# A change to a kernel

A Trainium2 kernel in raw Bass. Each change is traced through the code before it is run; then its result is given, and at the end why.

## The inputs

From the reference program:

~~~python
kernel_name = 'mk_conv_seq_d4_conv_nhwc768_r2_ee526c'
~~~

The reference program's inputs, by name, type and shape:

~~~text
x: float32 [2, 64, 64, 384]
L0_conv_w1: float32 [2, 8, 48, 48]
L0_conv_b1: float32 [2, 8, 48]
L0_conv_w2: float32 [2, 8, 48, 48]
L0_conv_b2: float32 [2, 8, 48]
L1_conv_ln1_g: float32 [384]
L1_conv_ln1_b: float32 [384]
L1_conv_ln2_g: float32 [384]
L1_conv_ln2_b: float32 [384]
L1_conv_w1: float32 [2, 8, 48, 48]
L1_conv_b1: float32 [2, 8, 48]
L1_conv_w2: float32 [2, 8, 48, 48]
L1_conv_b2: float32 [2, 8, 48]
L1_conv_mlp_w1: float32 [384, 1536]
L1_conv_mlp_b1: float32 [1536]
L1_conv_mlp_w2: float32 [1536, 384]
L1_conv_mlp_b2: float32 [384]
L2_conv_w1r: float32 [48, 48]
L2_conv_w1i: float32 [48, 48]
L2_conv_b1: float32 [48, 2]
L2_conv_w2r: float32 [48, 48]
L2_conv_w2i: float32 [48, 48]
L2_conv_b2: float32 [48, 2]
L3_conv_w1: float32 [8, 48, 48, 2]
L3_conv_b1: float32 [8, 48, 2]
L3_conv_w2: float32 [8, 48, 48, 2]
L3_conv_b2: float32 [8, 48, 2]
~~~

## The kernel

This version passes the check below. Parts that the changes do not touch are left out, as marked.

~~~python
from contextlib import ExitStack
import concourse.bass as bass
from concourse import mybir
ALU = mybir.AluOpType
ACT = mybir.ActivationFunctionType
F32 = mybir.dt.float32
F32R = mybir.dt.float32r
P = 128
BATCH, SIDE, CHANNELS = 2, 64, 384
BLOCKS, BLOCK = 8, 48
PAIR = 2 * BLOCK
PAIRS = CHANNELS // PAIR
HALF = SIDE // 2
HIDDEN = 4 * CHANNELS
KC, HC = CHANNELS // P, HIDDEN // P
# ... lines 16 to 18 left out
WPART = 2 * CHANNELS
WPARTS = KC * HIDDEN // WPART
# ... lines 21 to 24 left out
LAYERS = 4
SPAN = BATCH * HALF
CHAN = 8
# ... lines 28 to 45 stand in the diff
W_COLS = BIAS + 1
MINUS = ROWS
READY_SECOND = MINUS + BLOCK
READY_BIAS = READY_SECOND + PAIR
W_ALL = READY_BIAS + 1
W_STEPS = 6
class Layer:
    def __init__(self, index, kh, forward, inverse, act, shrink, norm):
        self.index, self.kh, self.forward, self.inverse = index, kh, forward, inverse
# ... lines 55 to 68 stand in the diff
        return slot, C_D2A if slot < BATCH else C_D2
LAYER = [Layer(0, SIDE, 1.0, 1.0 / SIDE, ACT.Relu, True, False),
         Layer(1, HALF, 1.0 / SIDE, 1.0, ACT.Gelu, False, True),
         Layer(2, SIDE, 1.0 / SIDE, 1.0, ACT.Relu, True, False),
         Layer(3, SIDE, 1.0 / SIDE, 1.0, ACT.Relu, True, False)]
SEGMENTS = [(0, BLOCKS), (BLOCKS, 2 * BLOCKS), (2 * BLOCKS, 4 * BLOCKS)]
UNITS = LAYERS * PAIRS
def layer_of(g):
    return LAYER[g // BLOCKS]
def groups_before(g):
    return sum(LAYER[n // BLOCKS].n for n in range(g))
GROUPS = [(g, t) for g in range(LAYERS * BLOCKS) for t in range(LAYER[g // BLOCKS].n)]
def spread_of(count):
# ... lines 82 to 109 stand in the diff
    return sum(TWINS * (2 if leads(n) else 4) for n in range(g)) + k * (2 if leads(g) else 4)
def z_shared_before(g, k=0):
    return sum(2 * TWINS for n in range(g) if leads(n)) + (2 * k if leads(g) else 0)
# ... lines 113 to 124 left out
def build(nc, x, consts, spectral, lncols, ln1, cols, w1, w2, b2, out):
    with ExitStack() as ctx:
        def sb(name, shape):
            return ctx.enter_context(nc.sbuf_tensor(name, shape, F32))
        def sbr(name, shape):
            return ctx.enter_context(nc.sbuf_tensor(name, shape, F32R))
        def sem(name):
            return ctx.enter_context(nc.semaphore(name))
        after = [nc.dram_tensor(f"after_{n}", (BATCH, SIDE * SIDE, CHANNELS), F32).ap() for n in range(4)]
        layer_in = [x, after[0], after[2], after[3]]
        layer_out = [after[0], after[1], after[3], out]
        const = sb("const", [P, C_COLS])
        lnrow = sb("lnrow", [P, 2, CHANNELS])
        colp = sb("colp", [P, HC + 2 * KC])
        stat = sb("stat", [P, 4, 6])
        mv = sb("mv", [P, SIDE, 2])
        rstd = sb("rstd", [P, SIDE])
        shift = sb("shift", [P, SIDE])
        lncol = sb("lncol", [P, 2, BLOCKS])
# ... lines 144 to 149 stand in the diff
        xs = [sb("xs0", [P, SIDE, PAIR])]
        with ExitStack() as scope:
            def sb(name, shape, dtype=F32):
                return scope.enter_context(nc.sbuf_tensor(name, shape, dtype))
            xs.extend([sb("xs1", [P, SIDE, PAIR]), sb("xs2", [P, SIDE, PAIR])])
            with nc.sbuf_tensor("wraw", [P, WPART], F32) as wraw:
                pass
# ... lines 157 to 167 stand in the diff
            def sb(name, shape, dtype=F32):
                return scope.enter_context(nc.sbuf_tensor(name, shape, dtype))
            om = sb("om", [P, 2, 4, CHANNELS])
# ... lines 171 to 185 left out
            gl = sb("gl", [P, 4, TOKENS], F32R)
            xh = sb("xh", [P, 2, 4, CHANNELS])
            mth[0] = sb("mth0", [P, KC, TOKENS], F32R)
# ... lines 189 to 197 stand in the diff
        x_loaded = [sem(f"x_loaded{n}") for n in range(3)]
        stored = [sem(f"stored{n}") for n in range(3)]
# ... lines 200 to 209 stand in the diff
        xt_ready = sem("xt_ready")
        st_done, mv_ready, rs_step, rstd_ready = sem("st_done"), sem("mv_ready"), sem("rs_step"), sem("rstd_ready")
        wpart_loaded, wpart_high = sem("wpart_loaded"), sem("wpart_high")
        w1_loaded, w1_low = sem("w1_loaded"), sem("w1_low")
        w2_loaded, w2_high, w2_low = sem("w2_loaded"), sem("w2_high"), sem("w2_low")
        m_loaded = [sem("m_loaded0"), sem("m_loaded1")]
        m_stored = [sem("m_stored0"), sem("m_stored1")]
        st2_done, mv2_ready, rs2_step, rstd2_ready = sem("st2_done"), sem("mv2_ready"), sem("rs2_step"), sem("rstd2_ready")
        xh_ready, skip_ready = sem("xh_ready"), sem("skip_ready")
        head_copied, tail_copied = sem("head_copied"), sem("tail_copied")
        turned, mt_ready, mt_high, mt_low = sem("turned"), sem("mt_ready"), sem("mt_high"), sem("mt_low")
        mm1_done, g_ready, g_high, g_low = sem("mm1_done"), sem("g_ready"), sem("g_high"), sem("g_low")
        mm2_done, om_ready = sem("mm2_done"), sem("om_ready")
        def basis(col, width=P):
            return const[:, col:col + width]
# ... lines 225 to 236 stand in the diff
            data = ps[j * SIDE:(j + 1) * SIDE, banks[0]:banks[1] + 1, :]
            return (to.rearrange("p (k b) c -> p k b c", b=BATCH),
                    data.rearrange("p b (c a k) -> p a k b c", a=2, k=HALF)[:, a])
# ... lines 240 to 244 left out
        block = ctx.enter_context(nc.Block())
        @block.sync
        def _(sp):
# ... lines 248 to 355 left out
        def _(pe):
            def f1(g, k):
                L = layer_of(g)
                chunk = CHUNKS * g + 2 * k + 1
                if L.norm and g == BLOCKS:
                    pe.wait_ge(rows_ready, SIDE)
                elif L.norm:
                    pe.wait_ge(xn_ready, chunk - CHUNKS * (BLOCKS + 1) + 1)
                else:
                    pe.wait_ge(xt_ready, chunk + 1 - (CHUNKS * BLOCKS if L.index > 1 else 0))
                free = z_before(g, k - 1 if leads(g) and k == TWINS - 1 else k)
                shared = z_shared_before(g, k - 1 if k == TWINS - 1 else 0)
                if free:
                    pe.wait_ge(z_ready, free)
                if shared:
                    pe.wait_ge(z_shared, shared)
# ... lines 372 to 377 stand in the diff
                        rows = slice(b * SIDE, (b + 1) * SIDE)
                        for j in range(2):
                            mm = pe.matmul(ps[j * SIDE:(j + 1) * SIDE, banks[b], c * SPAN:(c + 1) * SPAN],
                                           xn[rows, slot, first + j, :], const[rows, C_D1:C_D1 + SPAN],
                                           start=True, stop=True)
                mm.then_inc(f1_done, 1)
            def f2(g, t):
                L = layer_of(g)
                if t == 0:
                    pe.wait_ge(z_ready, z_before(g + 1))
                    if leads(g):
                        pe.wait_ge(z_shared, z_shared_before(g + 1))
                    if g == 0:
                        pe.wait_ge(s_second, 16)
                        pe.wait_ge(gap_clear, 1)
                start, size = L.groups[t]
                for n in range(size):
                    slot, col = L.column(start + n)
                    for a in range(2):
                        mm = pe.matmul(ps[a * SIDE:a * SIDE + BLOCK, F2_BANK, n * L.kh:(n + 1) * L.kh],
                                       z[:, g % 2, slot, :], basis(col + a * SIDE, L.kh), start=True, stop=True)
                mm.then_inc(f2_done, 1)
            def m1(g, t):
                L = layer_of(g)
# ... lines 402 to 407 left out
                for rows in (slice(0, SIDE), slice(SIDE, ROWS)):
                    mm = pe.matmul(ps[rows, M1_BANK, 0:width], w[unit % 2][0:MIX, g % 2, rows],
                                   zf[0:MIX, n % 2, 0:width], start=True, stop=True)
                mm.then_inc(m1_done, 1)
            def m2(g, t):
                L = layer_of(g)
                n = groups_before(g) + t
                pe.wait_ge(h_ready, n + 1)
                if n >= 2:
                    pe.wait_ge(u_ready, spread_of(n - 1))
                bank = M2_BANKS[n % 2]
# ... lines 419 to 424 stand in the diff
                        mm = pe.matmul(ps[b * SIDE:(b + 1) * SIDE, bank, p * PAIR:(p + 1) * PAIR],
                                       h[0:ROWS, n % 2, c * SIDE:(c + 1) * SIDE],
                                       mix[0:ROWS, g % 2, col:col + PAIR], start=True, stop=True)
                    mm.then_inc(m2_done, 1)
# ... lines 429 to 431 left out
                for q in range(size // BATCH):
                    for a in range(2):
                        col = READY_SECOND + a * BLOCK
                        mm = pe.matmul(ps[a * SIDE:(a + 1) * SIDE, bank, q * BLOCK:(q + 1) * BLOCK],
# ... lines 436 to 442 stand in the diff
                    if g == 0:
                        pe.wait_ge(s_const, 16)
# ... lines 445 to 474 stand in the diff
                for g in range(first, last):
                    L = layer_of(g)
                    for t in range(L.n):
                        if t:
# ... lines 479 to 521 stand in the diff
                if k >= 2:
                    pe.wait_ge(mt_ready, KC * r + k - 1 + i * (2 * KC))
                for j in range(4):
                    mm = pe.transpose(ps[:, TURN_BANKS[k % 2], j * P:(j + 1) * P],
                                      xh[:, r, j, k * P:(k + 1) * P], ident)
                mm.then_inc(turned, 1)
            def token_mlp():
                def first(r, i, n):
# ... lines 530 to 535 left out
                    for k in range(KC):
                        at = slice(k * HIDDEN + n * P, k * HIDDEN + (n + 1) * P)
                        for m, (a, b) in enumerate([(w1h, mth), (w1h, mtl), (w1l, mth)]):
                            mm = pe.matmul(ps[:, MM1_BANKS[n % 2], :], a[:, at], b[r][:, k, :],
                                           start=k == 0 and m == 0, stop=k == KC - 1 and m == 2)
                    mm.then_inc(mm1_done, 1)
                def second(r, i, n):
# ... lines 543 to 548 left out
                    for j in range(4):
                        part = slice(j * P, (j + 1) * P)
# ... lines 551 to 576 left out
        def _(act):
            def f1(g, k, pieces):
                act.wait_ge(f1_done, TWINS * g + k + 1)
                banks = LEAD_BANKS[k] if leads(g) else F1_BANKS
                for j, a in pieces:
                    to, data = spectrum_piece(g, k, j, a, banks)
                    act.activation(to, data, ACT.Copy, scale=layer_of(g).forward).then_inc(z_ready, 1)
# ... lines 584 to 591 left out
            def f2(g, t):
                L = layer_of(g)
                n = groups_before(g) + t
                act.wait_ge(f2_done, n + 1)
                width = L.groups[t][1] * L.kh
                to, data = zf[0:MIX, n % 2, 0:width], ps[0:MIX, F2_BANK, 0:width]
                if not L.norm:
                    act.activation(to, data, ACT.Copy).then_inc(zf_ready, 1)
                    return
                block = g - BLOCKS
                if g == BLOCKS and t == 0:
                    act.wait_ge(s_wts, 48)
                    act.wait_ge(col_ready, 1)
                done = act.activation(to, data, ACT.Identity, scale=lncol[0:MIX, 0, block:block + 1])
                if t:
                    done.then_inc(zf_ready, 1)
                else:
                    done.then_inc(zf_part, 1)
                    act.wait_ge(zf_part, block + 1)
                    step = slice(0, BATCH * L.kh, L.kh)
                    act.activation(zf[0:BLOCK, n % 2, step], ps[0:BLOCK, F2_BANK, step], ACT.Identity,
                                   scale=lncol[0:BLOCK, 0, block:block + 1],
                                   bias=lncol[0:BLOCK, 1, block:block + 1]).then_inc(zf_ready, 1)
            def m1(g, t):
                L = layer_of(g)
# ... lines 617 to 621 left out
            def m2(g, t):
                L = layer_of(g)
                act.wait_ge(m2_done, groups_before(g) + t + 1)
                bank = M2_BANKS[(groups_before(g) + t) % 2]
# ... lines 626 to 641 stand in the diff
            def spectral(first, last):
                if LAYER[first // BLOCKS].norm:
                    for r in range(SIDE):
# ... lines 645 to 647 left out
                for g in range(first, last):
                    L = layer_of(g)
                    for t in range(L.n):
                        late = at_slot(L.f1_at, t - 1) if g + 1 < last else []
# ... lines 652 to 657 stand in the diff
                            m1(g, t - 1)
# ... lines 659 to 682 stand in the diff
                            m2(g - 1, L.n - 1)
                        if g == 1 and 1 <= t <= WPARTS:
                            split(t - 1)
                g = last - 1
                m1(g, layer_of(g).n - 1)
# ... lines 688 to 694 stand in the diff
                act.wait_ge(turned, KC * r + k + 1 + i * (2 * KC))
                act.activation(mt[:, k, :], ps[:, TURN_BANKS[k % 2], :], ACT.Identity,
                               scale=colp[:, HC + k:HC + k + 1],
                               bias=colp[:, HC + KC + k:HC + KC + k + 1]).then_inc(mt_ready, 1)
            def token_mlp():
                def first(r, i, n):
# ... lines 701 to 705 left out
                    act.activation(gh[:, n % 4, :], g[:, n % 2, :], ACT.Copy).then_inc(g_high, 1)
# ... lines 707 to 711 left out
                def body(i, last):
                    tile(0, i, (1, i))
                    tile(1, i, None if last else (0, i + 1))
# ... lines 715 to 721 stand in the diff
                for n in range(HC // 2):
                    split_second(n)
# ... lines 724 to 736 left out
        def _(dve):
            def f1(g, k):
                dve.wait_ge(f1_done, TWINS * g + k + 1)
                for j, a in PIECES[2:4]:
                    to, data = spectrum_piece(g, k, j, a, LEAD_BANKS[k])
                    dve.tensor_scalar(to, data, layer_of(g).forward, None, ALU.mult).then_inc(z_shared, 1)
            def m2(g, t):
                L = layer_of(g)
                dve.wait_ge(m2_done, groups_before(g) + t + 1)
# ... lines 746 to 751 stand in the diff
                        dve.wait_ge(u_ready, spread_of(groups_before(g) + t))
                    dve.tensor_scalar(part, data, LAMBDA, -LAMBDA, ALU.min, ALU.max).then_inc(clamped, 1)
# ... lines 754 to 799 stand in the diff
                if n == CHUNKS:
                    dve.wait_ge(mv_ready, SIDE)
                    dve.wait_ge(rstd_ready, ROWCHUNKS)
                    dve.wait_ge(x_loaded[buffer_of(unit)], LOADS * (uses_before(unit) + 1))
                if k == 0 and g % 2 == 0:
                    dve.wait_ge(x_loaded[buffer_of(unit)], LOADS * (uses_before(unit) + 1))
                dve.wait_ge(sum_ready, n - RING + 1)
                to = xn[:, n % RING]
                mean = mv[:, :, 0].unsqueeze(1).to_broadcast([P, CHAN, SIDE])
                dve.tensor_tensor(to, channels(g, k), mean, ALU.subtract).then_inc(centred, 1)
                dve.wait_ge(centred, n - CHUNKS + 1)
                dve.tensor_tensor(to, to, rstd[:, :].unsqueeze(1).to_broadcast([P, CHAN, SIDE]),
                                  ALU.mult).then_inc(xn_ready, 1)
            def split_first(n):
# ... lines 814 to 818 left out
                dve.tensor_tensor(low, raw, high, ALU.subtract).then_inc(w1_low, 1)
            def spectral(first, last):
                norm = LAYER[first // BLOCKS].norm
                for k in range(TWINS):
                    f1(first, k)
                if norm:
                    for n in range(CHUNKS, CHUNKS + AHEAD):
                        centre(n)
# ... lines 827 to 861 stand in the diff
                    normalise(0, 0)
            def statistics(r, i):
                dve.wait_ge(m_loaded[r], 16 * BATCH + i * (16 * BATCH))
                for j in range(4):
                    dve.bn_stats(stat[:, j, :], xm[:, r, j, :]).then_inc(st2_done, 1)
                dve.wait_ge(st2_done, 4 * (r + 1) + i * 8)
                dve.tensor_copy(counts[:, :], stat[:, :, 0])
                for j in range(4):
                    dve.bn_aggr(mv2[:, r, j, :], stat[:, j, :]).then_inc(mv2_ready, 1)
# ... lines 871 to 927 left out
        def _(pool):
# ... lines 929 to 1009 left out
                    if g == 1:
                        weights(1)
# ... lines 1012 to 1020 stand in the diff
            spectral(*SEGMENTS[1])
            weights(2 * PAIRS + 1)
# ... lines 1023 to 1025 left out
def host_constants():
    import numpy as np
    n, f = np.arange(SIDE), 2 * np.pi / SIDE
    half = np.arange(HALF)
    col = np.stack([np.cos(f * np.outer(n, half)), -np.sin(f * np.outer(n, half))], 1)
    col[:, 1, 0] = (-1.0) ** n
# ... lines 1032 to 1039 stand in the diff
    d2a, d2b = np.block([[c, -s], [o, o]]), np.block([[o, o], [c, -s]])
    d5 = np.block([[c, s], [-s, c]])
    d5h = np.concatenate([d5[0:HALF], d5[SIDE:SIDE + HALF], np.zeros((SIDE, P))], 0)
# ... lines 1043 to 1049 left out
def pack_spectral(w1, b1, w2, b2, one):
    import numpy as np
    t = np.zeros((BLOCKS, P, W_COLS), np.float32)
    for row in range(2):
        rows = slice(row * SIDE, row * SIDE + BLOCK)
        for to in range(2):
# ... lines 1056 to 1064 left out
    for row in range(2):
# ... lines 1066 to 1103 left out
~~~

## The check

Each version is built for the chip and then run in the instruction-level simulator with its race detector on. The run must end, and the outputs must be finite and agree with the reference within bounds. A version can fail by a data race, a semaphore race, a deadlock, NaN or inf, wrong values, a read of memory that it has not written, or a refusal by the build. The simulator fills memory that was never written with NaN and refuses most reads of bytes that still belong to an earlier tile.

## Change 1, to the kernel above

~~~diff
--- before.py
+++ after.py
@@ -28,18 +28,22 @@
 CHUNKS = BLOCK // CHAN
 TWINS = CHUNKS // 2
 PIECES = ((0, 0), (0, 1), (1, 1), (1, 0))
+BURST_ROWS, BURST_PART = 32, 16
+BURSTS = SIDE // BURST_ROWS
 ROWCHUNK = 8
 ROWCHUNKS = SIDE // ROWCHUNK
 PARTS = 4
 PART_ROWS = SIDE // PARTS
 COLS = 8
 RING = CHUNKS
-AHEAD = 3
+AHEAD = 2
 STATS = PAIRS + 1
 SIGNS = 5
 C_D1 = 0
 C_D2, C_D2A, C_D2B, C_SIGN = [SPAN + P * n for n in range(4)]
-C_ID, C_D5, C_D5H, C_D6, C_COLS = [C_SIGN + SIGNS + P * n for n in range(5)]
+C_ID, C_D5, C_D5H, C_D6 = [C_SIGN + SIGNS + P * n for n in range(4)]
+C_COLS = C_D6 + 2 * SIDE
+TWO = BLOCK // 2
 ROWS = ONE_ROW + 1
 MIX = SIDE + BLOCK
 SECOND, BIAS = ROWS, ROWS + PAIR
@@ -55,14 +59,14 @@
         self.act, self.shrink, self.norm = act, shrink, norm
         self.full = kh == SIDE
         self.spread = 2 * BATCH if self.full else BATCH
-        self.first_rows = 1 if self.full else 0
+        self.first_burst = 1 if self.full else 0
         sizes = [6, 8, 8, 8, 8, 8, 8, 6, 6] if self.full else [16] * 4
         starts = [sum(sizes[:n]) for n in range(len(sizes))]
         self.groups = list(zip(starts, sizes))
         self.n = len(sizes)
-        self.f1_at = [0, 3, 6] if self.full else [0, 1, 2]
-        self.centre_at = [0, 0, 1, 2, 2, 3]
-        self.f5_at = [2, 3, 4, 5, 6, 7] if self.full else [1, 1, 2, 2, 3, 3]
+        self.f1_at = [2, 4, 6] if self.full else [1, 2, 3]
+        self.centre_at = [0, 1, 1, 2, 3, 3]
+        self.f5_at = [2, 3, 4, 5, 6, 6] if self.full else [1, 1, 2, 2, 3, 3]
     def column(self, slot):
         if slot >= SPAN:
             return slot - SPAN, C_D2B
@@ -82,28 +86,21 @@
     return sum(layer_of(g).spread for g, _ in GROUPS[:count])
 def imag_of(count):
     return sum(BATCH for g, _ in GROUPS[:count] if layer_of(g).norm)
-def drains(g, k):
-    last = [b for _, b in SEGMENTS if g < b][0]
-    return g == last - 1 or g == last - 2 and k >= layer_of(g).first_rows
-ROW_CHUNKS = [(g, k) for g in range(LAYERS * BLOCKS) for k in range(ROWCHUNKS)]
-def row_bank(g, k):
-    return 1 if drains(g, k) and k % 2 else 0
-def rows_to_clear(g, k):
-    n = ROWCHUNKS * g + k
-    earlier = [m for m in range(n) if row_bank(*ROW_CHUNKS[m]) == row_bank(g, k)]
-    return earlier[-1] + 1 if earlier else 0
+def segment_of(g):
+    return [segment for segment in SEGMENTS if segment[0] <= g][-1]
+def full_before(g):
+    return sum(layer_of(n).full for n in range(g))
 def shrunk_before(g):
     return sum(LAYER[n // BLOCKS].n for n in range(g) if LAYER[n // BLOCKS].shrink)
 def buffer_of(unit):
     return unit % 3 if unit < 2 * PAIRS else (unit - 2 * PAIRS) % 3
 def uses_before(unit):
     return sum(buffer_of(n) == buffer_of(unit) for n in range(unit))
-def rows_at(g, t):
+def bursts_at(g, t):
     if not layer_of(g).full:
-        return [(g - 2, 2 * t), (g - 2, 2 * t + 1)]
-    if t == layer_of(g).n - 1:
-        return [(g - 1, 0)]
-    return [(g - 2, t + 1)] if t < ROWCHUNKS - 1 else []
+        return [(g - 2, r) for r in range(BURSTS)] if t == 0 else []
+    return {1: [(g - 2, 1)], layer_of(g).n - 1: [(g - 1, 0)]}.get(t, [])
+STATS_AT = {0: (0, 1), 2: (2,), 3: (3,), 4: (4,), 5: (5,), 6: (6,), 7: (7,)}
 def leads(g):
     return any(g == first for first, _ in SEGMENTS)
 def z_before(g, k=0):
@@ -144,6 +141,7 @@
         mv2 = sb("mv2", [P, 2, 4, 2])
         rstd2 = sb("rstd2", [P, 2, 4])
         power = sb("power", [P, 1])
+        turned_last = sb("turned_last", [P, 2, BLOCK])
         eps = sb("eps", [P, 1])
         counts = sb("counts", [P, 4])
         w1h = sbr("w1h", [P, KC * HIDDEN])
@@ -157,11 +155,12 @@
             st = sb("st", [P, SIDE, STATS, 6])
             xn = sb("xn", [P, RING, CHAN, SIDE])
             z = sb("z", [P, 2, SPAN, BLOCK])
-            u = sb("u", [P, 2, BLOCK, SPAN + BATCH])
+            u = sb("u", [P, 2, BATCH, TWO, 2, HALF])
+            last = sb("last", [P, 2, BATCH, BLOCK])
             zf = sb("zf", [P, 2, COLS * SIDE])
             h = sb("h", [P, 2, COLS * SIDE])
             clamp = sb("clamp", [P, COLS * BLOCK])
-            v = sb("v", [P, 2, SIDE, BLOCK])
+            v = sb("v", [P, 2, BATCH, SIDE, TWO])
             wstage = sb("wstage", [P, 2, 2, W_COLS])
             w = [sb(f"w{n}", [P, 2, W_ALL]) for n in range(2)]
         with ExitStack() as scope:
@@ -189,9 +188,9 @@
             mtl[0] = sb("mtl0", [P, KC, TOKENS], F32R)
             gh = sb("gh", [P, 4, TOKENS], F32R)
         ps = ctx.enter_context(nc.psum_tensor("ps", [P, 8, 512], F32))
-        F1_BANKS, M2_BANKS, F6_BANKS = (0, 1), (4, 7), (6, 0)
-        F2_BANK, M1_BANK, F5_BANK = 2, 3, 5
-        LAST_BANKS = (F5_BANK, M1_BANK)
+        F1_BANKS, M2_BANKS, F5_BANKS = (0, 1), (4, 7), (5, 6)
+        F2_BANK, M1_BANK = 2, 3
+        BURST_BANKS, LAST_BURST_BANKS = (*F1_BANKS, *F5_BANKS), (M1_BANK, *M2_BANKS, F1_BANKS[0])
         LEAD_BANKS = (F1_BANKS, (6, 7), F1_BANKS)
         TURN_BANKS, MM1_BANKS, MM2_BANKS = (6, 7), (4, 5), (0, 1, 2, 3)
         s_first, s_second, s_const, s_wts = sem("s_first"), sem("s_second"), sem("s_const"), sem("s_wts")
@@ -200,10 +199,11 @@
         x_first = sem("x_first")
         w_loaded, w_ready = [sem("w_loaded0"), sem("w_loaded1")], sem("w_ready")
         f1_done, f2_done, m1_done, m2_done = sem("f1_done"), sem("f2_done"), sem("m1_done"), sem("m2_done")
-        f5_done, f6_done = sem("f5_done"), sem("f6_done")
+        f5_done, f6_half, f6_done = sem("f5_done"), sem("f6_half"), sem("f6_done")
         z_ready, zf_ready, h_ready = sem("z_ready"), sem("zf_ready"), sem("h_ready")
         clamped, u_ready, v_ready = sem("clamped"), sem("u_ready"), sem("v_ready")
-        res_ready, gap_clear, u_clear = sem("res_ready"), sem("gap_clear"), sem("u_clear")
+        res_ready, gap_clear = sem("res_ready"), sem("gap_clear")
+        last_ready, last_done, last_kept, v_whole = sem("last_ready"), sem("last_done"), sem("last_kept"), sem("v_whole")
         u_imag, z_shared = sem("u_imag"), sem("z_shared")
         centred, xn_ready, rows_ready, sum_ready = sem("centred"), sem("xn_ready"), sem("rows_ready"), sem("sum_ready")
         gained, zf_part, u_part, col_ready = sem("gained"), sem("zf_part"), sem("u_part"), sem("col_ready")
@@ -225,12 +225,25 @@
         ident = basis(C_ID)
         LOADS = 16 * BATCH * PARTS
         TURN_AT = 8
+        LAST_AT, LAST_SLOT, LAST_MOVES = COLS * BLOCK, 2, 16 * 2 * BATCH
         def image(a, b, first, rows, unit):
             i = unit % PAIRS
             return a[b].rearrange("(h w) c -> w h c", w=SIDE)[:, first:first + rows, i * PAIR:(i + 1) * PAIR]
-        def residual(g, first, rows):
-            n = g % 2
-            return xs[buffer_of(g // 2)][:, first:first + rows, n * BLOCK:(n + 1) * BLOCK]
+        def residual(g, first, half):
+            channel = g % 2 * BLOCK + half * TWO
+            return xs[buffer_of(g // 2)][:, first:first + BURST_PART, channel:channel + TWO]
+        def modes(g, rows, b, start, size):
+            return u[rows, g % 2, b].rearrange("p t j k -> p j t k")[:, :, :, start // BATCH:min(start + size, SPAN) // BATCH]
+        def inverse_bank(g, k):
+            if g + 1 < segment_of(g)[1]:
+                return F5_BANKS[k % 2]
+            return (M1_BANK, M2_BANKS[groups_before(g + 1) % 2])[k % 2]
+        def last_bank(g):
+            if g + 1 < segment_of(g)[1]:
+                return M2_BANKS[(groups_before(g + 1) + LAST_SLOT) % 2]
+            return M2_BANKS[(groups_before(g + 1) - 1) % 2]
+        def burst_banks(g, r):
+            return LAST_BURST_BANKS if r and g + 1 == segment_of(g)[1] else BURST_BANKS
         def spectrum_piece(g, k, j, a, banks):
             first = 2 * k * CHAN + j
             to = z[a * SIDE:(a + 1) * SIDE, g % 2, :, first:first + 2 * CHAN - 1:2]
@@ -372,6 +385,8 @@
                 banks = LEAD_BANKS[k] if leads(g) else F1_BANKS
                 if leads(g) and g and k == 1:
                     pe.wait_ge(res_ready, ROWCHUNKS * g)
+                if k == 0 and g - 3 >= segment_of(g)[0]:
+                    pe.wait_ge(res_ready, ROWCHUNKS * (g - 3) + 6)
                 for c in range(CHAN):
                     slot, first = (chunk - 1 + c // (CHAN // 2)) % RING, c % (CHAN // 2) * 2
                     for b in range(BATCH):
@@ -419,6 +434,8 @@
                 mix = w[g // 2 % 2]
                 start, size = L.groups[t]
                 if L.full:
+                    if t == LAST_SLOT and g > segment_of(g)[0]:
+                        f5_last(g - 1)
                     for c in range(size):
                         p, b = c // BATCH, c % BATCH
                         col = READY_SECOND if start + c < SPAN else MINUS
@@ -436,7 +453,16 @@
                                        h[0:ROWS, n % 2, q * SIDE:(q + 1) * SIDE],
                                        mix[0:ROWS, g % 2, col:col + BLOCK], start=True, stop=True)
                 mm.then_inc(m2_done, 1)
-            def f5(g, k, bank=F5_BANK, reuse=1):
+            def f5_last(g):
+                pe.wait_ge(last_ready, 2 * BATCH * full_before(g + 1))
+                bank = last_bank(g)
+                if g + 1 == segment_of(g)[1]:
+                    pe.wait_ge(u_ready, spread_of(groups_before(g + 1)))
+                for b in range(BATCH):
+                    mm = pe.matmul(ps[b * SIDE:(b + 1) * SIDE, bank, LAST_AT:LAST_AT + BLOCK],
+                                   basis(C_D5 + SIDE, SIDE), last[:, g % 2, b, :], start=True, stop=True)
+                mm.then_inc(last_done, 1)
+            def f5(g, k):
                 L = layer_of(g)
                 n = CHUNKS * g + k
                 if k == 0:
@@ -445,30 +471,48 @@
                     pe.wait_ge(u_ready, spread_of(groups_before(g + 1)))
                     if L.norm:
                         pe.wait_ge(u_imag, imag_of(groups_before(g + 1)))
-                    if L.norm and g % BLOCKS < 2:
-                        pe.wait_ge(u_clear, 2)
-                if n >= reuse:
-                    pe.wait_ge(v_ready, n + 1 - reuse)
+                if k < 2 and g - 1 >= segment_of(g)[0] and g + 1 < segment_of(g)[1]:
+                    pe.wait_ge(res_ready, ROWCHUNKS * (g - 1) + 7 + k)
+                if n >= 2:
+                    pe.wait_ge(v_ready, n - 1)
+                b, bank = k // TWINS, inverse_bank(g, k)
                 for c in range(CHAN):
+                    first = k % TWINS * CHAN + c
                     for a in range(2):
                         mm = pe.matmul(ps[a * SIDE:(a + 1) * SIDE, bank, c * SIDE:(c + 1) * SIDE],
-                                       u[:, g % 2, k * CHAN + c, BATCH * a:BATCH * a + SPAN],
+                                       u[:, g % 2, b, first].rearrange("p j k -> p (j k)"),
                                        basis((C_D5 if L.full else C_D5H) + a * SIDE, SIDE),
                                        start=True, stop=True)
                 mm.then_inc(f5_done, 1)
-            def f6(g, k):
-                n = ROWCHUNKS * g + k
-                if k == 0:
+            def f6(g, r):
+                first, last = segment_of(g)
+                column = C_D6 if layer_of(g).full else C_D6 + SIDE
+                if r == 0:
                     pe.wait_ge(v_ready, CHUNKS * (g + 1))
-                clear = rows_to_clear(g, k)
-                if clear:
-                    pe.wait_ge(res_ready, clear)
-                rows = slice(k * ROWCHUNK, (k + 1) * ROWCHUNK)
-                for a in range(2):
-                    mm = pe.matmul(ps[a * SIDE:(a + 1) * SIDE, F6_BANKS[row_bank(g, k)], 0:ROWCHUNK * BLOCK],
-                                   basis(C_D6 + a * SIDE, SIDE), v[:, g % 2, rows, :].rearrange("p h c -> p (h c)"),
-                                   start=True, stop=True)
-                mm.then_inc(f6_done, 1)
+                    if layer_of(g).full:
+                        pe.wait_ge(v_whole, LAST_MOVES * full_before(g + 1))
+                    if g + 1 == last:
+                        pe.wait_ge(res_ready, ROWCHUNKS * g)
+                    elif layer_of(g).full:
+                        pe.wait_ge(z_ready, z_before(min(g + 3, last)))
+                elif g + 1 == last:
+                    pe.wait_ge(res_ready, ROWCHUNKS * g + 1)
+                else:
+                    pe.wait_ge(res_ready, ROWCHUNKS * g + 4)
+                for step in range(2):
+                    if step:
+                        pe.wait_ge(f6_half, BURSTS * g + r + 1)
+                    for n, bank in enumerate(burst_banks(g, r)):
+                        part, half = n // 2, n % 2
+                        a = part ^ step
+                        quadrant = slice((2 * a + half) * HALF, (2 * a + half + 1) * HALF)
+                        rows = slice(r * BURST_ROWS + part * BURST_PART, r * BURST_ROWS + (part + 1) * BURST_PART)
+                        for b in range(BATCH):
+                            mm = pe.matmul(ps[b * SIDE:(b + 1) * SIDE, bank, 0:BURST_PART * TWO],
+                                           const[quadrant, column:column + SIDE],
+                                           v[quadrant, g % 2, b, rows, :].rearrange("p h c -> p (h c)"),
+                                           start=step == 0, stop=step == 1)
+                    mm.then_inc(f6_done if step else f6_half, 1)
             def spectral(first, last):
                 for k in range(TWINS):
                     f1(first, k)
@@ -479,43 +523,38 @@
                             m1(g, t - 1)
                         elif g > first:
                             m1(g - 1, layer_of(g - 1).n - 1)
-                        rows = [r for r in rows_at(g, t) if r[0] >= first]
+                        bursts = [r for r in bursts_at(g, t) if r[0] >= first]
                         ahead = at_slot(L.f1_at, t) if g + 1 < last else []
                         behind = at_slot(L.f5_at, t) if g > first else []
                         if not L.full:
-                            for r in rows[0:1]:
-                                f6(*r)
-                        f2(g, t)
-                        if L.full:
-                            for r in rows:
-                                f6(*r)
                             for k in ahead:
                                 f1(g + 1, k)
-                        for k in behind[0:1]:
-                            f5(g - 1, k)
-                        if not L.full:
-                            for r in rows[1:]:
-                                f6(*r)
+                        f2(g, t)
+                        for r in bursts[0:1]:
+                            f6(*r)
+                        if L.full:
                             for k in ahead:
                                 f1(g + 1, k)
-                        for k in behind[1:]:
+                        for k in behind:
                             f5(g - 1, k)
                         if t:
                             m2(g, t - 1)
                         elif g > first:
                             m2(g - 1, layer_of(g - 1).n - 1)
+                        for r in bursts[1:]:
+                            f6(*r)
                 g = last - 1
                 m1(g, layer_of(g).n - 1)
-                for k in range(L.first_rows, 4):
-                    f6(g - 1, k)
+                f6(g - 1, L.first_burst)
                 m2(g, layer_of(g).n - 1)
-                f6(g - 1, 4)
+                for r in range(L.first_burst + 1, BURSTS):
+                    f6(g - 1, r)
                 for k in range(CHUNKS):
-                    if k < 3:
-                        f6(g - 1, 5 + k)
-                    f5(g, k, LAST_BANKS[k % 2], 2)
-                for k in range(ROWCHUNKS):
-                    f6(g, k)
+                    f5(g, k)
+                    if k == 1 and L.full:
+                        f5_last(g)
+                for r in range(BURSTS):
+                    f6(g, r)
             def turn(r, i, k):
                 if k == 0:
                     pe.wait_ge(xh_ready, 4 * (r + 1) + i * 8)
@@ -626,16 +665,25 @@
                 start, size = L.groups[t]
                 for b in range(BATCH):
                     part = slice(SIDE + b * HALF, SIDE + (b + 1) * HALF)
-                    act.activation(u[HALF:SIDE, g % 2, :, start + b:start + size:BATCH],
-                                   ps[part, bank, 0:size // BATCH * BLOCK].rearrange("p (s c) -> p c s", c=BLOCK),
+                    act.activation(modes(g, slice(HALF, SIDE), b, start, size),
+                                   ps[part, bank, 0:size // BATCH * BLOCK].rearrange("p (s j t) -> p j t s", j=2, t=TWO),
                                    ACT.Copy).then_inc(u_imag, 1)
-            def f5(g, k, bank=F5_BANK):
+            def f5(g, k):
                 act.wait_ge(f5_done, CHUNKS * g + k + 1)
                 if k == 0 and g >= 2:
-                    act.wait_ge(f6_done, ROWCHUNKS * (g - 1))
-                act.activation(v[:, g % 2, :, k * CHAN:(k + 1) * CHAN],
-                               ps[:, bank, :].rearrange("p (c h) -> p h c", h=SIDE), ACT.Copy,
+                    act.wait_ge(f6_done, BURSTS * (g - 1))
+                first = k % TWINS * CHAN
+                act.activation(v[:, g % 2, k // TWINS, :, first:first + CHAN],
+                               ps[:, inverse_bank(g, k), :].rearrange("p (c h) -> p h c", h=SIDE), ACT.Copy,
                                scale=layer_of(g).inverse).then_inc(v_ready, 1)
+            def place_last(g):
+                act.wait_ge(v_ready, CHUNKS * (g + 1))
+                act.wait_ge(last_kept, full_before(g + 1))
+                for b in range(BATCH):
+                    for j in range(2):
+                        row = SIDE + j * HALF
+                        act.dma_start(v[row:row + 1, g % 2, b], turned_last[b * SIDE:(b + 1) * SIDE, g % 2, j * TWO:(j + 1) * TWO]
+                                      ).then_inc(v_whole, 16)
             def split(m):
                 act.wait_ge(wpart_loaded, 16 * (m + 1))
                 act.activation(w1h[:, m * WPART:(m + 1) * WPART], wraw[:, :], ACT.Copy).then_inc(wpart_high, 1)
@@ -652,6 +700,8 @@
                         ahead = at_slot(L.f1_at, t) if g + 1 < last else []
                         behind = at_slot(L.f5_at, t) if g > first else []
                         if L.full:
+                            if t == L.f5_at[-1] + 1 and g > first:
+                                place_last(g - 1)
                             for k in late:
                                 f1(g + 1, k, PIECES[2:3])
                         if t:
@@ -659,24 +709,19 @@
                         elif g > first:
                             m1(g - 1, layer_of(g - 1).n - 1)
                         if not L.full:
-                            for k in late:
-                                f1(g + 1, k, PIECES[2:4])
+                            for k in ahead:
+                                f1(g + 1, k, PIECES[0:2])
                         f2(g, t)
                         if L.full:
                             for k in late:
                                 f1(g + 1, k, PIECES[3:4])
                             for k in ahead:
                                 f1(g + 1, k, PIECES[0:2])
-                        for k in behind[0:1]:
+                        else:
+                            for k in ahead:
+                                f1(g + 1, k, PIECES[2:4])
+                        for k in behind:
                             f5(g - 1, k)
-                        if not L.full:
-                            for k in ahead:
-                                f1(g + 1, k, PIECES[0:1])
-                        for k in behind[1:]:
-                            f5(g - 1, k)
-                        if not L.full:
-                            for k in ahead:
-                                f1(g + 1, k, PIECES[1:2])
                         if L.norm and t:
                             m2(g, t - 1)
                         elif L.norm and g > first:
@@ -688,7 +733,9 @@
                 if layer_of(g).norm:
                     m2(g, layer_of(g).n - 1)
                 for k in range(CHUNKS):
-                    f5(g, k, LAST_BANKS[k % 2])
+                    f5(g, k)
+                if layer_of(g).full:
+                    place_last(g)
             def turn(r, i, k):
                 if r == 0 and k == 0 and first_of(i):
                     act.wait_ge(s_wts, 48)
@@ -715,7 +762,7 @@
                 def split_second(n):
                     at = slice(n * CHANNELS, (n + 1) * CHANNELS)
                     act.activation(w2h[:, at], w2raw[:, at], ACT.Copy).then_inc(w2_high, 1)
-                act.wait_ge(res_ready, ROWCHUNKS * (2 * BLOCKS - 1) + 1)
+                act.wait_ge(res_ready, ROWCHUNKS * (2 * BLOCKS - 1) + 2)
                 act.activation(xm[:, 0, :, CHANNELS - PAIR:], xs[buffer_of(2 * PAIRS - 1)][:, 0:4, :],
                                ACT.Copy).then_inc(head_copied, 1)
                 act.wait_ge(w2_loaded, 16)
@@ -746,6 +793,8 @@
                 bank = M2_BANKS[(groups_before(g) + t) % 2]
                 start, size = L.groups[t]
                 if L.full:
+                    if t == LAST_SLOT and g > segment_of(g)[0]:
+                        f5_last(g - 1)
                     pairs = size // BATCH
                     part, data = clamp[:, 0:pairs * PAIR], ps[:, bank, 0:pairs * PAIR]
                     if groups_before(g) + t:
@@ -754,46 +803,57 @@
                     dve.wait_ge(clamped, shrunk_before(g) + t + 1)
                     for b, a in ((0, 0), (0, 1), (1, 1), (1, 0)):
                         mine, to = slice(b * SIDE, (b + 1) * SIDE), slice(a * SIDE, (a + 1) * SIDE)
-                        whole, limited = (d[mine].rearrange("p (s a c) -> p a c s", a=2, c=BLOCK)[:, a]
+                        if start + size > SPAN:
+                            whole, limited = (d[mine, (pairs - 1) * PAIR + a * BLOCK:][:, 0:BLOCK] for d in (ps[:, bank, 0:pairs * PAIR], clamp[:, 0:pairs * PAIR]))
+                            dve.tensor_tensor(last[to, g % 2, b, :], whole, limited, ALU.subtract).then_inc(last_ready, 1)
+                        kept = (min(start + size, SPAN) - start) // BATCH
+                        whole, limited = (d[mine].rearrange("p (s a j t) -> p a j t s", a=2, j=2, t=TWO)[:, a, :, :, 0:kept]
                                           for d in (data, part))
-                        dve.tensor_tensor(u[to, g % 2, :, start + b:start + size:BATCH], whole, limited,
-                                          ALU.subtract).then_inc(u_ready, 1)
+                        dve.tensor_tensor(modes(g, to, b, start, size), whole, limited, ALU.subtract).then_inc(u_ready, 1)
                     return
                 for b in range(BATCH):
                     data = ps[b * HALF:(b + 1) * HALF, bank, 0:size // BATCH * BLOCK]
-                    dve.tensor_copy(u[0:HALF, g % 2, :, start + b:start + size:BATCH],
-                                    data.rearrange("p (s c) -> p c s", c=BLOCK)).then_inc(u_ready if t else u_part, 1)
+                    dve.tensor_copy(modes(g, slice(0, HALF), b, start, size),
+                                    data.rearrange("p (s j t) -> p j t s", j=2, t=TWO)).then_inc(u_ready if t else u_part, 1)
                 if t == 0:
                     block = g - BLOCKS
                     if block == 0:
                         dve.wait_ge(s_wts, 48)
                     dve.wait_ge(u_part, BATCH * (block + 1))
-                    mean = u[0:1, g % 2, :, 0:BATCH]
-                    offset = lnrow[0:1, 1, block * BLOCK:(block + 1) * BLOCK].unsqueeze(2).to_broadcast([1, BLOCK, BATCH])
-                    dve.scalar_tensor_tensor(mean, offset, float(SIDE), mean, ALU.mult, ALU.add).then_inc(u_ready, BATCH)
-            def f6(g, k):
-                n = ROWCHUNKS * g + k
-                L = layer_of(g)
-                if L.norm and k == 0:
+                    offset = lnrow[0:1, 1, block * BLOCK:(block + 1) * BLOCK].rearrange("p (j t) -> p j t", j=2)
+                    for b in range(BATCH):
+                        mean = u[0:1, g % 2, b, :, :, 0].rearrange("p t j -> p j t")
+                        dve.scalar_tensor_tensor(mean, offset, float(SIDE), mean, ALU.mult, ALU.add).then_inc(u_ready, 1)
+            def f5_last(g):
+                dve.wait_ge(last_done, full_before(g + 1))
+                if full_before(g) >= 2:
+                    dve.wait_ge(v_whole, LAST_MOVES * (full_before(g) - 1))
+                dve.tensor_scalar(turned_last[:, g % 2, :], ps[:, last_bank(g), LAST_AT:LAST_AT + BLOCK], layer_of(g).inverse, None,
+                                  ALU.mult).then_inc(last_kept, 1)
+            def f6(g, r):
+                if layer_of(g).norm and r == 0:
                     dve.wait_ge(sum_ready, CHUNKS * (g - BLOCKS + 1))
-                dve.wait_ge(f6_done, n + 1)
-                to = residual(g, k * ROWCHUNK, ROWCHUNK)
-                dve.tensor_tensor(to, ps[:, F6_BANKS[row_bank(g, k)], 0:ROWCHUNK * BLOCK].rearrange("p (h c) -> p h c", c=BLOCK),
-                                  to, ALU.add).then_inc(res_ready, 1)
+                dve.wait_ge(f6_done, BURSTS * g + r + 1)
+                for n, bank in enumerate(burst_banks(g, r)):
+                    to = residual(g, r * BURST_ROWS + n // 2 * BURST_PART, n % 2)
+                    dve.tensor_tensor(to, ps[:, bank, 0:BURST_PART * TWO].rearrange("p (h c) -> p h c", c=TWO),
+                                      to, ALU.add).then_inc(res_ready, 1)
+            def row_statistics(g, k):
                 last = g >= BLOCKS - 2
-                if L.index == 0 and (g % 2 or last):
-                    dve.wait_ge(res_ready, n + 1)
-                    if g == 1 and k == 0:
-                        dve.wait_ge(wpart_high, WPARTS)
+                if g % 2 == 0 and not last:
+                    return
+                dve.wait_ge(res_ready, ROWCHUNKS * g + 2 * (k // 2 + 1))
+                if g == 1 and k == 0:
+                    dve.wait_ge(wpart_high, WPARTS)
+                for r in range(k * ROWCHUNK, (k + 1) * ROWCHUNK):
+                    data = xs[buffer_of(g // 2)][:, r, :]
+                    if last:
+                        data = data[:, g % 2 * BLOCK:(g % 2 + 1) * BLOCK]
+                    dve.bn_stats(st[:, r, g - PAIRS + 1 if last else g // 2, :], data).then_inc(st_done, 1)
+                if g == BLOCKS - 1:
+                    dve.wait_ge(st_done, (STATS - 1) * SIDE + (k + 1) * ROWCHUNK)
                     for r in range(k * ROWCHUNK, (k + 1) * ROWCHUNK):
-                        data = xs[buffer_of(g // 2)][:, r, :]
-                        if last:
-                            data = data[:, g % 2 * BLOCK:(g % 2 + 1) * BLOCK]
-                        dve.bn_stats(st[:, r, g - PAIRS + 1 if last else g // 2, :], data).then_inc(st_done, 1)
-                    if g == BLOCKS - 1:
-                        dve.wait_ge(st_done, (STATS - 1) * SIDE + (k + 1) * ROWCHUNK)
-                        for r in range(k * ROWCHUNK, (k + 1) * ROWCHUNK):
-                            dve.bn_aggr(mv[:, r, :], st[:, r].rearrange("p a b -> p (a b)")).then_inc(mv_ready, 1)
+                        dve.bn_aggr(mv[:, r, :], st[:, r].rearrange("p a b -> p (a b)")).then_inc(mv_ready, 1)
             def centre(n):
                 g, k = BLOCKS + n // CHUNKS, n % CHUNKS
                 unit = g // 2
@@ -827,35 +887,43 @@
                 for g in range(first, last):
                     L = layer_of(g)
                     for t in range(L.n):
-                        rows = [r for r in rows_at(g, t) if r[0] >= first]
+                        bursts = [r for r in bursts_at(g, t) if r[0] >= first]
                         ahead = [CHUNKS * (g + 1 - first) + k + AHEAD for k in at_slot(L.centre_at, t)] if norm else []
                         ahead = [n for n in ahead if n < CHUNKS * (last - first)]
-                        for r in rows[0:1]:
+                        for n in ahead:
+                            centre(n)
+                        for r in bursts[0:1]:
                             f6(*r)
-                        for n in ahead[0:1]:
-                            centre(n)
-                        for r in rows[1:]:
-                            f6(*r)
-                        for n in ahead[1:]:
-                            centre(n)
+                        if L.index == 0 and g - 2 >= first:
+                            for k in STATS_AT.get(t, ()):
+                                row_statistics(g - 2, k)
                         if t:
                             m2(g, t - 1)
                         elif g > first:
                             m2(g - 1, layer_of(g - 1).n - 1)
+                        for r in bursts[1:]:
+                            f6(*r)
                         if norm:
                             n = 2 * (L.n * (g - last + 2) + t) - L.n
                             if 0 <= n < HC:
                                 split_first(n)
                                 split_first(n + 1)
                 g = last - 1
-                for k in range(L.first_rows, 4):
-                    f6(g - 1, k)
+                if norm:
+                    f6(g - 1, 0)
                 m2(g, layer_of(g).n - 1)
-                for k in range(4, ROWCHUNKS):
-                    f6(g - 1, k)
-                for k in range(ROWCHUNKS):
-                    f6(g, k)
-                    if norm and k == 2:
+                f6(g - 1, BURSTS - 1)
+                if L.full:
+                    f5_last(g)
+                if L.index == 0:
+                    for k in range(ROWCHUNKS):
+                        row_statistics(g - 1, k)
+                for r in range(BURSTS):
+                    f6(g, r)
+                    if L.index == 0:
+                        for k in range(r * ROWCHUNKS // BURSTS, (r + 1) * ROWCHUNKS // BURSTS):
+                            row_statistics(g, k)
+                    if norm and r == 0:
                         dve.wait_ge(head_copied, 1)
                         statistics(0, 0)
                 if norm:
@@ -1012,9 +1080,6 @@
             spectral(*SEGMENTS[0])
             pool.wait_ge(s_wts, 48)
             pool.tensor_scalar(lncol[:, 1, :], lncol[:, 1, :], float(SIDE), None, ALU.mult).then_inc(col_ready, 1)
-            pool.wait_ge(f5_done, CHUNKS * BLOCKS)
-            for n in range(2):
-                pool.memset(u[0:SIDE, n, :, SPAN:], 0.0).then_inc(u_clear, 1)
             for k in range(ROWCHUNKS):
                 root(k)
             weights(PAIRS + 1)
@@ -1032,8 +1097,9 @@
     d1 = np.tile(col.reshape(SIDE, SPAN), (BATCH, 1))
     inv = 2 * col.transpose(1, 2, 0)
     inv[:, 0] /= 2
-    inv[1] = np.roll(inv[1], -1, 0)
-    d6 = np.einsum("akw,bd->akbdw", inv, np.eye(BATCH)).reshape(P, P)
+    cut = inv.copy()
+    cut[1, 0] = 0
+    d6 = np.concatenate([np.repeat(t[:, None], 2, 1).reshape(P, SIDE) for t in (inv, cut)], 1)
     c, s = np.cos(f * np.outer(n, n)), np.sin(f * np.outer(n, n))
     o = np.zeros((SIDE, SIDE))
     d2 = np.block([[c, -s], [s, c]])
~~~

### Trace

1. Hunks in order.
 - Constants: BURSTS = 2, AHEAD 3→2, D6 becomes two 64-column tables, TWO = 24.
 - Layer: new f1_at, centre_at, f5_at, first_burst.
 - Helpers: `bursts_at`, `full_before`, STATS_AT.
 - SBUF: `turned_last` added, `u` and `v` reshaped, `last` added.
 - Banks: F5 takes (5,6), bursts take (0,1,5,6) or (3,4,7,0).
 - Semaphores: f6_half, last_ready, last_done, last_kept, v_whole added; u_clear removed.
 - PE: f1 wait, f5_last, f5, and a two-step f6 with K=32.
 - ACT: f5 layout, place_last DMAs, slot order, and the head copy waits for +2.
 - DVE: m2 split with `last`, f5_last, f6, row_statistics, centre order.
 - Pool: memset removed. Host: d6.

2. Space. Old `u` is 2·48·66·4 = 25344 B. New `u` is 2·2·24·2·32·4 = 24576 B and `last` is 768 B, together 25344 B. `v` stays at 24576 B. Only `turned_last` adds 384 B. The first scope:
 - const 3860, lnrow 3072, small tensors 1376, turned_last 384 and w1h 18432 give 27124.
 - Three xs add 73728, giving 100852.
 - st 7680, xn 12288, z 24576, u+last 25344, zf+h 8192, clamp 1536, v 24576, wstage 3360 and w 4128 (taking ONE_ROW = 112, whose line is left out) add 111680.
 - The total is 212532 B against about 208 KiB. It fits by about 300 B, less a little padding. The second scope's list is partly left out.

3. Does the new mode layout agree between producer and consumer? DVE m2 reads PSUM as (s a j t) and writes `modes`, p j t k. PE f5 takes `u[:, g % 2, b, first]` as (j k), so its output partition is a·64+j·32+k. ACT writes `v[..., k // TWINS, :, first:]` with first = 0, 8, 16. f6 uses quadrant 2a+half, and d6 repeats each 32-row table twice at a·64+half·32+k. These agree.

4. The mode at slots 64 and 65. The old f5 for a=1 read slots 2..65 with columns C_D5+SIDE, and inv[1] was rolled. The new f5_last uses `basis(C_D5 + SIDE, SIDE)` on `last`, and inv[1,0] meets rows 64 and 96. place_last puts channel half j into row SIDE+j·32, so the arithmetic is unchanged. For the norm layer, `cut` zeroes row 0 of the second half. The removed memset cleared only slots ≥64, which no longer exist, and its wait u_clear goes with it. Rows 64..127 of `u` in that layer hold finite data from segment 0, against zeros in d5h.

5. Counts for `last`. Starts are 0,6,14,...,54,60. Only start 60, size 6 exceeds 64, giving 4 last_ready, which is 2·BATCH. kept = 2, pairs-1 = 2. u_ready still gets 4. In norm t=0, two single increments replace one of BATCH, so the total is still 2.

6. M2 bank with f5_last in columns 384..431. At m2(g,2) PE has waited `u_ready, spread_of(n - 1)`, so that bank's readers are gone. DVE waits m2_done for that same slot before reading, so PE has left the bank. The next PE write there, m2(g,4), waits for u_ready of slot 2, issued on DVE after the read, and DVE is a strict FIFO. In the tail, last_bank is the other M2 bank from inverse_bank; for g=7, 72%2=0 gives bank 4 for f5 and bank 7 for last. Disjoint.

7. f6 row tiles. The Trainium skill's PSUM page warns that different row tiles must not write one bank at once. Step 0 gives banks 0,1,5,6 the quadrants 0,1,2,3. Step 1 gives 2,3,0,1, after `pe.wait_ge(f6_half, BURSTS * g + r + 1)`. Calls run in ascending (g,r): norm t=0 does both, and the tail does g-1 and then g. Both b writes start their own quadrants, then accumulate with start=False. 16·24 = 384 columns fit in one bank.

8. Burst bank reuse, full layer, middle g.
 - f6(g-2,1) at t=1 waits res 8(g-2)+4.
 - f1(g+1,0) at t=2 waits 8(g-2)+6, when banks 0 and 1 are read.
 - f5(g-1,0/1) wait +7 and +8, when banks 5 and 6 are read.
 - f6(g-1,0) at t=8 waits all v_ready, and z_ready for f1(g+1), whose last pieces ACT does at t=7.
 
 No overlap remains. In the norm layer f6(g-2,0) has no z wait of its own, but f2(g,0) just before it waits z_before(g+1). That closes it.

9. Tail banks. f6(last-2,·) follows f5(last-2,k<2), which waited for the whole previous burst. f6(7,0) waits res 56. f6(7,1) on (3,4,7,0) waits 57, so bank 0 is read. Banks 3 and 4 are closed by v_ready 48. Bank 7 is closed by v_whole, which follows last_kept. For g=15 nothing is in `last`, and f5 waited on u_ready and u_imag. f1(8,1) waits res 64 for banks 6 and 7; f1(8,0) follows rows_ready, which comes from statistics behind those reads.

10. v_whole. Four DMAs of 16 make 64 per group, equal to LAST_MOVES. Could the next group's increments meet this group's wait? place_last(g+1) waits v_ready of f5(g+1), issued on PE after f6(g,0), which waited `v_whole`. So no two groups' moves are in flight together. ACT waits v_ready before a move overwrites rows 64/96, and f5(g+2) waits f6_done. turned_last reuse waits LAST_MOVES·(full_before-1), which is the right group. The source [64,24] and destination [1,64,24] have equal element counts in equal order. The shapes differ by a unit dim, and the Trainium skill does not say whether a builder accepts that.

11. Deadlock by slot. ACT place_last at t=7 needs f5(g-1,5) at t=6 and DVE m2(g,2) at t=3, both earlier. PE f6 at t=8 needs those. DVE f6 at t=8 precedes m2(g,7), as on PE. In the full tail, PE f6(6,1) needs res 52, which DVE gave at t=8. In the norm tail both engines run f6(14,0), m2, f6(14,1).

12. centre with AHEAD=2. Iteration 8 runs n=8; 9,10; 11; 12,13. f1(9,0/1/2) need counts 2,4,6 at t=1,2,3, all present. centre(12) needs the sum for chunk 6, whose f1 is at t=1. The line raising sum_ready is left out.

13. Statistics and stores. Each 16 rows end at 2 more res_ready, so k//2+1 is right and 16-row parts keep their old counts. Groups 1,3,5,6,7 give 320 st_done. The head copy needs rows 0..3 of both halves, hence +2. In `row_statistics` and PE `f6` the local `last` never touches the buffer; `f5_last` and DVE m2 see the tensor.

14. Legality. m2's tensor_tensor has three free dims (j,t,k), matching the three 3-D patterns. K=32 operands share one quadrant, and start partitions are 0/32/64/96.

15. No fault was found. The riskiest new access is the place_last DMA into rows 64 and 96 of `v`, closed by `pe.wait_ge(v_whole, LAST_MOVES * full_before(g + 1))`. Residual risks are the unit-dim DMA shape and the tight space. The forecast is a pass.

Verdict before the run: it passes the check (chance of passing: 82 in 100).

### Result

The version passed the check. It also gave the right result on a Trainium2 chip.

## Why change 1 passed

A near version failed with a data race:

~~~text
PsumBankConflict: PSUM bank conflict (core 0): PE WRITE(ps) and the earlier PE WRITE(ps) both use PSUM bank 0, partitions 0-31, and nothing orders them: the earlier instruction is PE instruction #805 and engine PE is only synchronized with PE instructions through #782. PSUM collision: two Tensor Engine matmuls from different row tiles (stationary operands at SBUF partitions 0 and 64, tiling mode 32x64) write the same PSUM bank quadrant (partitions 0-63 and 0-63) without ordering. The PE array runs different row tiles of one tiling mode concurrently; on trn2 this is NRT error 1004 (PSUM_COLLISION) at 4 or more fp32 columns per matmul and silently wrong sums at 1-2 columns.
[cut]
~~~

From that version to this one:

~~~diff
--- before.py
+++ after.py
@@ -200,5 +200,5 @@
         w_loaded, w_ready = [sem("w_loaded0"), sem("w_loaded1")], sem("w_ready")
         f1_done, f2_done, m1_done, m2_done = sem("f1_done"), sem("f2_done"), sem("m1_done"), sem("m2_done")
-        f5_done, f6_done = sem("f5_done"), sem("f6_done")
+        f5_done, f6_half, f6_done = sem("f5_done"), sem("f6_half"), sem("f6_done")
         z_ready, zf_ready, h_ready = sem("z_ready"), sem("zf_ready"), sem("h_ready")
         clamped, u_ready, v_ready = sem("clamped"), sem("u_ready"), sem("v_ready")
@@ -501,4 +501,6 @@
                     pe.wait_ge(res_ready, ROWCHUNKS * g + 4)
                 for step in range(2):
+                    if step:
+                        pe.wait_ge(f6_half, BURSTS * g + r + 1)
                     for n, bank in enumerate(burst_banks(g, r)):
                         part, half = n // 2, n % 2
@@ -511,5 +513,5 @@
                                            v[quadrant, g % 2, b, rows, :].rearrange("p h c -> p (h c)"),
                                            start=step == 0, stop=step == 1)
-                mm.then_inc(f6_done, 1)
+                    mm.then_inc(f6_done if step else f6_half, 1)
             def spectral(first, last):
                 for k in range(TWINS):
@@ -544,7 +546,8 @@
                 g = last - 1
                 m1(g, layer_of(g).n - 1)
-                for r in range(L.first_burst, BURSTS):
+                f6(g - 1, L.first_burst)
+                m2(g, layer_of(g).n - 1)
+                for r in range(L.first_burst + 1, BURSTS):
                     f6(g - 1, r)
-                m2(g, layer_of(g).n - 1)
                 for k in range(CHUNKS):
                     f5(g, k)
@@ -907,7 +910,8 @@
                                 split_first(n + 1)
                 g = last - 1
+                if norm:
+                    f6(g - 1, 0)
                 m2(g, layer_of(g).n - 1)
-                for r in range(L.first_burst, BURSTS):
-                    f6(g - 1, r)
+                f6(g - 1, BURSTS - 1)
                 if L.full:
                     f5_last(g)
~~~

The easiest place to break was the two-step burst in PE `f6`. Each bank gets a K=32 product with `start=step == 0` and a second one with `stop=step == 1`. With `a = part ^ step`, bank 0 takes quadrant 0 (SBUF partitions 0-31) first and quadrant 2 (partitions 64-95) second. These are two row tiles adding into one bank.

The PSUM page of the Trainium skill and the message give the same rule: different row tiles of one tiling mode may not write one bank quadrant at the same time, and software must order them. PE issue order is not enough. `pe.wait_ge(f6_half, BURSTS * g + r + 1)` orders them, because `mm.then_inc(f6_done if step else f6_half, 1)` sits on the last matmul of step 0. Within one step the four row tiles go to four different banks.

The near version has neither the wait nor the increment. Its message names bank 0, partitions 0-31, with stationary operands "at SBUF partitions 0 and 64, tiling mode 32x64", which fits those two steps.

By the code, not run, the near version also deadlocks in the norm tail. PE `f6(14, 1)` waits for `res_ready` 116 before the last `m2`, while DVE waits in that `m2` before `f6(14, 0)`. The last two hunks cure this.

The trace in hindsight. Step 7 decided it: it raised the row-tile hazard, worked out the quadrants 0,1,2,3 and then 2,3,0,1, and closed it with the `f6_half` wait. Step 11 closed the tail order that the near version has wrong. The recounts agree: 212532 B, `res_ready` 52, 56 and 57, 64 per group on `v_whole`, 320 on `st_done`.

Step 2 took ONE_ROW = 112 from a left-out line. Step 9's `rows_ready` claim and step 12's `sum_ready` rest on left-out lines too. The pass settles two doubts: the `place_last` DMA with its unit dimension is accepted, and the tight space fits. The right result on the chip agrees with both.

To carry over. When a change splits a matmul's contraction into row tiles of one tiling mode that accumulate in one PSUM bank, check for a wait or an explicit drain between the tiles, since PE issue order does not order them. When a burst moves around another stage in a tail, compare the order on both engines.
